# A change to a kernel

A Trainium2 kernel in Tile. Each change is traced through the code before it is run; then its result is given, and at the end why.

## The inputs

From the reference program:

~~~python
kernel_name = 'mk_cond_seq_d2_seqx_r2_ed7e4c'
~~~

The reference program's inputs, by name, type and shape:

~~~text
x: float32 [128, 128, 1024]
itok_B_1_2: int32 [128]
L0_cond_W_down: float32 [3, 1024, 512]
L0_cond_b_down: float32 [3, 512]
L0_cond_W_up: float32 [3, 512, 1024]
L0_cond_b_up: float32 [3, 1024]
L0_cond_gamma: float32 [3, 1024]
L0_cond_beta: float32 [3, 1024]
L1_cond_W_down: float32 [3, 1024, 512]
L1_cond_b_down: float32 [3, 512]
L1_cond_W_up: float32 [3, 512, 1024]
L1_cond_b_up: float32 [3, 1024]
L1_cond_ln_w: float32 [3, 1024]
L1_cond_ln_b: float32 [3, 1024]
~~~

## The kernel

This version passes the check below.

~~~python
import heapq
import itertools
from contextlib import ExitStack
import concourse.bass as bass
import concourse.tile as tile
from concourse import mybir
from concourse.bass import ds, ts
from concourse._compat import with_exitstack
F32 = mybir.dt.float32
I32 = mybir.dt.int32
AF = mybir.ActivationFunctionType
ALU = mybir.AluOpType
ENG = mybir.EngineType
AX = mybir.AxisListType
P = 128
SQ = 32
NQ = P // SQ
LN_EPS = 1e-05
@with_exitstack
def kernel_body(
    ctx: ExitStack,
    tc: tile.TileContext,
    x: bass.AP,
    itok: bass.AP,
    layers: list,
    out: bass.AP,
):
    nc = tc.nc
    B, S, H = x.shape
    R, _, K = layers[0][0].shape
    assert S == P and B == P and H == 2 * K and R == 3
    NPAIR = (B - R + 1) // 2
    W = H
    FIRST = ["B11", "B21", "T3", "B22", "T1", "T2", "T4"]
    ORDER = ["B11", "B21", "T2", "T1", "T3", "B22", "T4"]
    const = ctx.enter_context(tc.tile_pool(name="const", bufs=1))
    wpool = ctx.enter_context(tc.tile_pool(name="weights", bufs=1))
    work = ctx.enter_context(tc.tile_pool(name="work", bufs=2))
    small = ctx.enter_context(tc.tile_pool(name="small", bufs=3))
    psum = ctx.enter_context(tc.tile_pool(name="psum", bufs=2, space=bass.MemoryType.PSUM))
    dram = ctx.enter_context(tc.tile_pool(name="mid", bufs=1, space=bass.MemoryType.DRAM))
    NI = NPAIR + 1
    hd = [dram.tile([2, S, K], F32, tag=f"hd{n}", name=f"hd{n}") for n in range(NI)]
    mid = [dram.tile([2, S, H], F32, tag=f"mid{n}", name=f"mid{n}") for n in range(NI)]
    scratch = {
        (layer, up): {
            t: dram.tile([P, R, W], F32, tag=f"{t}_{layer}{up}", name=f"{t}_{layer}{up}")
            for t in ("T1", "T2", "T3", "T4")
        }
        for layer in range(2)
        for up in (0, 1)
    }
    def flat(tag, bufs, name, size=2048):
        return work.tile([P, size], F32, tag=tag, name=name, bufs=bufs)
    def block_rows(layer, up, name, q, r):
        w = layers[layer][2 if up else 0]
        rows, cols = w.shape[1] // NQ, w.shape[2] // 2
        k, n = int(name[1]) - 1, int(name[2]) - 1
        src = w[r, ds(q * rows + k * rows // 2, rows // 2), ts(n, cols)]
        return src.rearrange("(j i) c -> i j c", i=SQ)
    def load_block(dst, layer, up, name, roles):
        cols = layers[layer][2 if up else 0].shape[2] // 2
        for q in range(NQ):
            for k, r in enumerate(roles):
                nc.sync.dma_start(
                    dst[ts(q, SQ), k].rearrange("p (j c) -> p j c", c=cols),
                    block_rows(layer, up, name, q, r),
                )
    def weight_tile(name):
        return wpool.tile([P, R, W], F32, tag="w", name=name, bufs=8)
    def table(v, tag):
        t = wpool.tile([P, R, H], F32, tag=tag, name=tag)[:, :, 0 : v.shape[1]]
        nc.scalar.dma_start(t, v.rearrange("(o r) n -> o r n", o=1).to_broadcast((P, R, v.shape[1])))
        return t
    def bias_table(v, tag):
        n = v.shape[1] // 2
        t = table(v, tag)
        nc.vector.tensor_tensor(t[:, :, n:], t[:, :, n:], t[:, :, 0:n], ALU.subtract)
        return t
    def first_weights():
        t = {}
        for name in ("B11", "B21", "B12", "B22"):
            t[name] = weight_tile(name + "_00")
            load_block(t[name], 0, 0, name, range(R))
        return t
    def first_sums(t):
        for name in ("T1", "T2", "T4"):
            t[name] = weight_tile(name + "_00")
        for r in range(R):
            nc.vector.tensor_tensor(t["T1"][:, r], t["B12"][:, r], t["B11"][:, r], ALU.subtract)
            nc.vector.tensor_tensor(t["T2"][:, r], t["B22"][:, r], t["T1"][:, r], ALU.subtract)
        for r in range(R):
            nc.vector.tensor_tensor(t["B12"][:, r], t["B22"][:, r], t["B12"][:, r], ALU.subtract)
            nc.vector.tensor_tensor(t["T4"][:, r], t["B21"][:, r], t["T2"][:, r], ALU.subtract)
        t["T3"] = t.pop("B12")
    def load_later(layer, up, r):
        u = wpool.tile([P, 3, W], F32, tag="bu", name="sums_u")
        v = wpool.tile([P, 3, W], F32, tag="gamma", name="sums_v")
        for k, name in enumerate(("B11", "B12", "B22")):
            load_block(u[:, k : k + 1], layer, up, name, [r])
        load_block(v[:, 0:1], layer, up, "B21", [r])
        return u, v
    def later_sums(layer, up, r, u, v):
        nc.vector.tensor_tensor(v[:, 1], u[:, 1], u[:, 0], ALU.subtract)
        nc.vector.tensor_tensor(v[:, 2], u[:, 2], v[:, 1], ALU.subtract)
        nc.vector.tensor_tensor(u[:, 1], u[:, 2], u[:, 1], ALU.subtract)
        nc.vector.tensor_tensor(v[:, 0], v[:, 0], v[:, 2], ALU.subtract)
        for name, src in (("T1", v[:, 1]), ("T2", v[:, 2]), ("T3", u[:, 1]), ("T4", v[:, 0])):
            nc.sync.dma_start(scratch[layer, up][name][:, r], src)
    def load_weight(t, layer, up, name):
        t[name] = weight_tile(f"{name}_{layer}{up}")
        if name[0] == "B":
            load_block(t[name], layer, up, name, range(R))
        else:
            nc.sync.dma_start(t[name], scratch[layer, up][name])
    area = flat("s", 3, "sorting", 1792)
    used = [0]
    def f32(shape, name):
        n = 1
        for k in shape[1:]:
            n *= k
        piece = area[:, used[0] : used[0] + n]
        used[0] += n
        assert used[0] <= 1152
        if len(shape) == 3:
            piece = piece.rearrange("p (a b) -> p a b", b=shape[2])
        return piece
    def clamped(raw, shape, name):
        low = f32(shape, name)
        nc.vector.tensor_scalar(low, raw, float(-R), float(R - 1), ALU.max, ALU.min)
        wrap = f32(shape, name)
        nc.vector.tensor_scalar(wrap, low, 0.0, float(R), ALU.is_lt, ALU.mult)
        nc.vector.tensor_tensor(low, low, wrap, ALU.add)
        return low
    raw_row = const.tile([P, B], I32, name="raw_row")
    nc.sync.dma_start(raw_row, itok.rearrange("(o b) -> o b", o=1).to_broadcast((P, B)))
    raw_col = const.tile([P, 1], I32, name="raw_col")
    nc.sync.dma_start(raw_col, itok.rearrange("(b o) -> b o", o=1))
    weights = first_weights()
    iota_i = const.tile([P, B], I32, name="iota_i")
    nc.gpsimd.iota(iota_i, [[1, B]], base=0, channel_multiplier=0)
    iota_c = const.tile([P, 1], I32, name="iota_c")
    nc.gpsimd.iota(iota_c, [[0, 1]], base=0, channel_multiplier=1)
    iota_row, iota_col = f32([P, B], "iota_row"), f32([P, 1], "iota_col")
    nc.vector.tensor_copy(iota_row, iota_i)
    nc.vector.tensor_copy(iota_col, iota_c)
    mhalf = const.tile([P, 2], F32, name="mhalf")
    nc.vector.memset(mhalf, -0.5)
    eps = const.tile([P, 1], F32, name="eps")
    nc.vector.memset(eps, LN_EPS)
    role_row = clamped(raw_row, [P, B], "role_row")
    role_col = clamped(raw_col, [P, 1], "role_col")
    eq, lower = f32([P, B], "eq"), f32([P, B], "lower")
    nc.vector.tensor_scalar(eq, role_row, role_col, None, ALU.is_equal)
    nc.vector.tensor_scalar(lower, iota_row, iota_col, None, ALU.is_lt)
    nc.vector.tensor_tensor(lower, lower, eq, ALU.mult)
    rank = f32([P, 1], "rank")
    nc.vector.tensor_reduce(rank, lower, AX.X, ALU.add)
    count = f32([P, R], "count")
    hit = f32([P, B], "hit")
    for r in range(R):
        nc.vector.tensor_scalar(hit, role_row, float(r), None, ALU.is_equal)
        nc.vector.tensor_reduce(count[:, r : r + 1], hit, AX.X, ALU.add)
    count_i = const.tile([P, R], I32, name="count_i")
    nc.vector.tensor_copy(count_i, count)
    odd_i = const.tile([P, R], I32, name="odd_i")
    nc.vector.tensor_scalar(odd_i, count_i, 1, None, ALU.bitwise_and)
    odd, even = f32([P, R], "odd"), f32([P, R], "even")
    nc.vector.tensor_copy(odd, odd_i)
    nc.vector.tensor_tensor(even, count, odd, ALU.subtract)
    own = f32([P, 3], "own")
    nc.vector.memset(own, 0.0)
    pref = f32([P, R, 3], "pref")
    nc.vector.memset(pref, 0.0)
    sel = f32([P, R], "sel")
    for r in range(R):
        nc.vector.tensor_copy(pref[:, r, 0:1], even[:, r : r + 1])
        if r:
            nc.vector.tensor_tensor(
                pref[:, r, 1:2], pref[:, r - 1, 1:2], even[:, r - 1 : r], ALU.add
            )
            nc.vector.tensor_tensor(
                pref[:, r, 2:3], pref[:, r - 1, 2:3], odd[:, r - 1 : r], ALU.add
            )
        nc.vector.tensor_scalar(sel[:, r : r + 1], role_col, float(r), None, ALU.is_equal)
        nc.vector.scalar_tensor_tensor(
            own, pref[:, r], sel[:, r : r + 1], own, ALU.mult, ALU.add
        )
    slot, left, move = f32([P, 1], "slot"), f32([P, 1], "left"), f32([P, 1], "move")
    nc.vector.tensor_tensor(slot, own[:, 1:2], rank, ALU.add)
    nc.vector.tensor_tensor(left, rank, own[:, 0:1], ALU.is_ge)
    nc.vector.scalar_tensor_tensor(
        move, own[:, 2:3], float(B - R + 1), slot, ALU.add, ALU.subtract
    )
    nc.vector.scalar_tensor_tensor(slot, move, left, slot, ALU.mult, ALU.add)
    onehot = f32([P, B], "onehot")
    nc.vector.tensor_scalar(onehot, iota_row, slot, None, ALU.is_equal)
    def gathered(col, name):
        wide = f32([P, SQ], name + "_wide")
        nc.vector.tensor_copy(wide, col.to_broadcast((P, SQ)))
        ps = psum.tile([P, 512], F32, tag="a", name=name + "_ps", bufs=2)
        nc.tensor.matmul(ps[0:SQ, 0:B], wide, onehot, start=True, stop=True)
        t = const.tile([1, B], I32, name=name)
        nc.vector.tensor_copy(t, ps[0:1, 0:B])
        return t
    zero = area[:, 1152:1792]
    nc.gpsimd.memset(zero, 0.0)
    for t in ("b", "e"):
        for k in range(3):
            ps = psum.tile([P, 512], F32, tag=t, name=f"{t}_{k}", bufs=3)
            nc.tensor.matmul(ps, zero[:, 0:P], zero[:, P:640], start=True, stop=True)
    perm = gathered(iota_col, "perm")
    role = gathered(role_col, "role")
    def reg(t, s, engines, top):
        return nc.values_load(
            t[0:1, s : s + 1],
            engines=engines,
            min_val=0,
            max_val=top,
            skip_runtime_bounds_check_because="computed on the chip, always in this range",
        )
    def roles(n, engines):
        if n < NPAIR:
            r = reg(role, 2 * n, engines, R - 1)
            return [r, r]
        return [reg(role, 2 * n + s, engines, R - 1) for s in range(2)]
    def samples(n, engine):
        return [reg(perm, 2 * n + s, [engine], B - 1) for s in range(2)]
    def quartered(t, srcs):
        for s, src in enumerate(srcs):
            n = src.shape[-1] // NQ
            for q in range(NQ):
                nc.sync.dma_start(
                    t[s][ts(q, SQ)], src[:, ts(q, n)].rearrange("(a t) c -> t a c", t=SQ)
                )
    def x_of(layer, n, engine):
        if layer:
            return [mid[n][s] for s in range(2)]
        return [x[ds(i, 1)].rearrange("o s h -> (o s) h") for i in samples(n, engine)]
    def winograd_sums(dst, a):
        half = a.shape[2] // 2
        a11, a12, a21, a22 = (a[:, i, ts(k, half)] for i in range(2) for k in range(2))
        nc.gpsimd.tensor_tensor(dst[:, 1], a11, a21, ALU.subtract)
        nc.gpsimd.tensor_tensor(a21, a21, a22, ALU.add)
        nc.gpsimd.tensor_tensor(dst[:, 0], a21, a11, ALU.subtract)
        nc.gpsimd.tensor_tensor(dst[:, 2], a12, dst[:, 0], ALU.subtract)
    def product(ps, a, w, r, cols, start=False):
        n = a.shape[1]
        for j in range(n):
            nc.tensor.matmul(
                ps[:, 0:cols],
                a[:, j],
                w[:, ds(r, 1), ts(j, cols)],
                start=start and j == 0,
                stop=j == n - 1,
                skip_group_check=True,
            )
    BANKS = {"b": 3, "a": 2, "e": 3}
    def bank(t, tag):
        return psum.tile([P, 512], F32, tag=t, name=f"{t}{tag}", bufs=BANKS[t])
    def seeded(t, tag, bias, r, cols):
        ps = bank(t, tag)
        k = "be".index(t)
        nc.scalar.copy(ps[:, 0:cols], bias[:, ds(r, 1), ts(k, cols)].rearrange("p o n -> p (o n)"))
        return ps
    def item_products(item, cols):
        n, a, w, rr, sums = item.n, item.a, item.w, item.rr, item.sums
        half = a.shape[2] // 2
        A = lambda i, k: a[:, i, ts(k, half)]
        ps = {}
        seed = lambda t, key, r: ps.update({key: seeded(t, item.tag, item.bias, r, cols)})
        if n < NPAIR:
            r = rr[0]
            def s1():
                product(ps["b"], A(0, 0), w["B11"], r, cols)
                item.begin(0, 0, ps["b"])
            def s2():
                ps["a"] = bank("a", item.tag)
                product(ps["a"], A(0, 1), w["B21"], r, cols, True)
                item.end(0, 0, ps["a"])
            def s3():
                product(ps["b"], sums[:, 0], w["T2"], r, cols)
                item.begin(0, 1, ps["b"])
            def s4():
                product(ps["e"], A(1, 0), w["T1"], r, cols)
                item.begin(1, 1, ps["e"])
            def s5():
                product(ps["b"], sums[:, 1], w["T3"], r, cols)
                item.end(1, 1, ps["b"])
            def s6():
                product(ps["e"], sums[:, 2], w["B22"], r, cols)
                item.end(0, 1, ps["e"])
            def s7():
                product(ps["b"], A(1, 1), w["T4"], r, cols)
                item.whole(1, 0, ps["b"])
            steps = [(2 * i, f) for i, f in enumerate((s1, s2, s3, s4, s5, s6, s7))]
            return steps + [(-4, lambda: seed("b", "b", r)), (1.5, lambda: seed("e", "e", r))]
        def left_over(s):
            r = rr[s]
            def t1():
                product(ps[s, "b"], A(s, 0), w["B11"], r, cols)
                item.begin(s, 1, ps[s, "b"])
                product(ps[s, "b"], A(s, 1), w["B21"], r, cols)
                item.whole(s, 0, ps[s, "b"])
            def t2():
                product(ps[s, "e"], A(s, 0), w["T1"], r, cols)
                product(ps[s, "e"], A(s, 1), w["B22"], r, cols)
                item.end(s, 1, ps[s, "e"])
            return [
                (6 * s - 4, lambda: seed("b", (s, "b"), r)),
                (6 * s - 1, lambda: seed("e", (s, "e"), r)),
                (6 * s, t1),
                (6 * s + 3, t2),
            ]
        return left_over(0) + left_over(1)
    class Down:
        LOAD, REST, PREPARE = -11.9, -11.8, -8.8
        def __init__(self, layer, n, w, tables):
            self.layer, self.n, self.w, self.bias = layer, n, w, tables[0]
            self.tag = f"d{layer}_{n}"
        def load(self):
            self.xq = [
                flat("q", 4, f"xq{self.tag}_{s}", H).rearrange("p (a c) -> p a c", a=NQ)
                for s in range(2)
            ]
            quartered(self.xq, x_of(self.layer, self.n, ENG.SP))
        def load_rest(self):
            pass
        def prepare(self):
            self.a = flat("t", 3, "xT" + self.tag).rearrange("p (s j c) -> p s j c", s=2, c=P)
            for s in range(2):
                nc.vector.transpose(
                    self.a[:, s].rearrange("p j (a t) -> p j a t", t=SQ),
                    self.xq[s].rearrange("p a (j i) -> p j a i", i=SQ),
                )
            self.sums = None
            if self.n < NPAIR:
                self.sums = flat("s", 3, "S" + self.tag, 1792)[:, 0:1536].rearrange(
                    "p (m j c) -> p m j c", m=3, c=P
                )
                winograd_sums(self.sums, self.a)
            self.rr = roles(self.n, [ENG.PE, ENG.Activation])
        def products(self):
            return [(0 if self.n < NPAIR else -0.5, self.first)] + item_products(self, K // 2)
        def first(self):
            self.h = flat("h", 2, "h" + self.tag, K * 2).rearrange("p (s n) -> p s n", s=2)
        def part(self, s, k):
            return self.h[:, s, ts(k, K // 2)]
        def begin(self, s, k, ps):
            nc.scalar.copy(self.part(s, k), ps[:, 0 : K // 2])
        def end(self, s, k, ps):
            y = self.part(s, k)
            nc.vector.tensor_tensor(y, ps[:, 0 : K // 2], y, ALU.add)
            nc.scalar.activation(y, y, AF.Gelu)
        def whole(self, s, k, ps):
            nc.scalar.activation(self.part(s, k), ps[:, 0 : K // 2], AF.Gelu)
        def finish(self):
            at = 12.5
            return [(at, lambda: nc.scalar.dma_start(hd[self.n].rearrange("s p n -> p s n"), self.h))]
    class Up:
        LOAD, REST, PREPARE = -11.5, -7, -5.5
        def __init__(self, layer, n, w, tables):
            self.layer, self.n, self.w, self.tables = layer, n, w, tables
            self.bias = tables[0]
            self.tag = f"u{layer}_{n}"
        def load(self):
            self.hq = flat("q", 4, "hq" + self.tag, H).rearrange(
                "p (s a c) -> p s a c", s=2, a=NQ
            )
            quartered([self.hq[:, s] for s in range(2)], [hd[self.n][s] for s in range(2)])
        def load_rest(self):
            self.x = flat("t", 3, "x" + self.tag).rearrange("p (s n) -> p s n", s=2)
            for s, src in enumerate(x_of(self.layer, self.n, ENG.SP)):
                nc.sync.dma_start(self.x[:, s], src)
        def prepare(self):
            both = flat("s", 3, "hT" + self.tag, 1792)
            self.a = both[:, 0:1024].rearrange("p (s j c) -> p s j c", s=2, c=P)
            for s in range(2):
                nc.vector.transpose(
                    self.a[:, s].rearrange("p j (a t) -> p j a t", t=SQ),
                    self.hq[:, s].rearrange("p a (j i) -> p j a i", i=SQ),
                )
            self.sums = None
            if self.n < NPAIR:
                self.sums = both[:, 1024:1792].rearrange("p (m j c) -> p m j c", m=3, c=P)
                winograd_sums(self.sums, self.a)
            self.rr = roles(self.n, [ENG.PE, ENG.DVE, ENG.Pool, ENG.Activation])
            self.stat = small.tile([P, 2, 2], F32, tag="stat", name="stat" + self.tag)
        def products(self):
            return item_products(self, H // 2)
        def part(self, s, k):
            return self.x[:, s, ts(k, H // 2)]
        def begin(self, s, k, ps):
            y = self.part(s, k)
            nc.vector.tensor_tensor(y, ps, y, ALU.add)
        def end(self, s, k, ps):
            y = self.part(s, k)
            nc.vector.scalar_tensor_tensor(
                y, ps, 1.0, y, ALU.mult, ALU.add, accum_out=self.stat[:, s, k : k + 1]
            )
        whole = end
        def finish(self):
            steps = []
            for s in range(2):
                t = (10.4 if self.n < NPAIR else 6 * s + 3.4) if s == 0 else 12.4
                one = lambda n: small.tile([P, 2], F32, tag=n, name=n + self.tag, bufs=6)
                box = {}
                row = lambda k, s=s: self.tables[k][:, ds(self.rr[s], 1), :].rearrange(
                    "p o n -> p (o n)"
                )
                def squares(s=s, box=box, one=one):
                    part, box["m"], box["v"] = one("part"), one("mean"), one("var")
                    nc.scalar.mul(part, self.stat[:, s], -1.0 / H)
                    m, v = box["m"][:, 0:1], box["v"][:, 0:1]
                    nc.scalar.activation(m, part[:, 0:1], AF.Identity, bias=part[:, 1:2])
                    box["o"] = flat("q", 4, f"o{self.tag}_{s}", H)
                    nc.scalar.activation(box["o"], self.x[:, s], AF.Square, bias=m, accum_out=v)
                    nc.scalar.activation(v, v, AF.Identity, bias=eps, scale=1.0 / H)
                    nc.gpsimd.tensor_tensor(v, v, mhalf[:, 0:1], ALU.pow)
                def scaled(s=s, box=box, row=row):
                    nc.vector.scalar_tensor_tensor(
                        box["o"], self.x[:, s], box["m"][:, 0:1], row(1), ALU.add, ALU.mult
                    )
                def stored(s=s, box=box, row=row):
                    o, v = box["o"], box["v"][:, 0:1]
                    if s == 0:
                        nc.scalar.mul(o, o, v)
                        nc.gpsimd.tensor_tensor(o, o, row(2), ALU.add)
                    else:
                        nc.vector.scalar_tensor_tensor(o, o, v, row(2), ALU.mult, ALU.add)
                    if self.layer == 0:
                        dst = mid[self.n][s]
                    else:
                        i = reg(perm, 2 * self.n + s, [ENG.SP], B - 1)
                        dst = out[ds(i, 1)].rearrange("o s h -> (o s) h")
                    nc.sync.dma_start(dst, o)
                steps += [(t, squares), (t + 1.3, scaled), (t + 3.1, stored)]
            return steps
    SLOTS = 7
    events = []
    count_ = itertools.count()
    def at(time, step):
        heapq.heappush(events, (time, next(count_), step))
    bd = [bias_table(layers[0][1], "beta")]
    first_sums(weights)
    state = {(0, 0): (weights, bd)}
    later = [(layer, up, r) for layer, up in ((0, 1), (1, 0), (1, 1)) for r in range(R)]
    phases = [(0, 0), (0, 1), (1, 0), (1, 1)]
    def begin(ph):
        layer, up = ph
        v = layers[layer]
        if up:
            state[ph] = ({}, [bias_table(v[3], "bu"), table(v[4], "gamma")])
        else:
            state[ph] = ({}, [bias_table(v[1], "bu")])
    def move_bias(ph):
        state[ph] = (state[ph][0], [bias_table(layers[ph[0]][1], "beta")])
    def make(ph, n, box):
        layer, up = ph
        box["item"] = (Up if up else Down)(layer, n, *state[ph])
    sequence = list(range(NPAIR // 2)) + [NPAIR] + list(range(NPAIR // 2, NPAIR))
    for k, ph in enumerate(phases):
        for m, n in enumerate(sequence):
            base = SLOTS * (k * NI + m)
            box = {}
            kind = Up if ph[1] else Down
            at(base + kind.LOAD, lambda ph=ph, n=n, box=box: (make(ph, n, box), box["item"].load()))
            at(base + kind.REST, lambda box=box: box["item"].load_rest())
            def go(box=box, base=base):
                item = box["item"]
                item.prepare()
                for time, step in item.products() + item.finish():
                    at(base + time, step)
            at(base + kind.PREPARE, go)
            if ph == (1, 0) and m == NI // 2:
                at(base, lambda: move_bias((1, 0)))
        if k + 1 < len(phases):
            nxt = phases[k + 1]
            at(base - 2 * SLOTS, lambda nxt=nxt: begin(nxt))
            if nxt[1]:
                end = base + 2 * SLOTS - 1
                at(end, lambda nxt=nxt: state[nxt][1].append(table(layers[nxt[0]][5], "beta")))
            names = FIRST if k == 0 else ORDER
            for i, name in enumerate(ORDER):
                free = 2 * ORDER.index(names[i - 1]) if i else -SLOTS
                at(base + free + 0.75, lambda nxt=nxt, name=name: load_weight(state[nxt][0], *nxt, name))
    for i, job in enumerate(later):
        uv = []
        at(SLOTS * (4 + 2 * i) + 0.25, lambda job=job, uv=uv: uv.extend(load_later(*job)))
        at(SLOTS * (5 + 2 * i) + 0.25, lambda job=job, uv=uv: later_sums(*job, *uv))
    while events:
        heapq.heappop(events)[2]()
_INS = [
    "x", "itok_B_1_2",
    "L0_cond_W_down", "L0_cond_b_down", "L0_cond_W_up", "L0_cond_b_up", "L0_cond_gamma", "L0_cond_beta",
    "L1_cond_W_down", "L1_cond_b_down", "L1_cond_W_up", "L1_cond_b_up", "L1_cond_ln_w", "L1_cond_ln_b",
]
def kernel(**inputs):
    import numpy as _np
    import concourse.bacc as _bacc
    import concourse.tile as _tile
    from concourse import mybir as _mybir
    from concourse.bass_utils import run_bass_kernel_spmd as _run
    nc = _bacc.Bacc("TRN2", target_bir_lowering=False, num_devices=1)
    arrays, args = {}, []
    for name in _INS:
        a = _np.ascontiguousarray(inputs[name])
        arrays[f"in_{name}_dram"] = a
        args.append(nc.dram_tensor(f"in_{name}_dram", a.shape, _mybir.dt.from_np(a.dtype), kind="ExternalInput").ap())
    shape = inputs["x"].shape
    out = nc.dram_tensor("out_0_dram", shape, F32, kind="ExternalOutput").ap()
    with _tile.TileContext(nc) as tc:
        kernel_body(tc, args[0], args[1], [args[2:8], args[8:14]], out)
    r = _run(nc, [arrays], core_ids=[0])
    return r.results[0]["out_0_dram"]
~~~

## The check

Each version is built for the chip and then run in the instruction-level simulator with its race detector on. The run must end, and the outputs must be finite and agree with the reference within bounds. A version can fail by a data race, a semaphore race, a deadlock, NaN or inf, wrong values, a read of memory that it has not written, or a refusal by the build. The simulator fills memory that was never written with NaN and refuses most reads of bytes that still belong to an earlier tile. Tile gives a tile its slot at its first write; tiles of one tag take their slots in the order in which the code first writes them, while other ready work may be reordered; a deadlock over slots is found when the kernel is built. The race detector takes semaphore waits and drains, with what follows from them, as order. Queue order serves between TensorE's matmuls and transposes, except in the row-tile case below; on another engine it does not order a compute instruction's write after an earlier compute instruction's read, whatever the distance. It also counts as data races, when nothing orders them, two engines on one PSUM bank and 32-partition quadrant, reads included; two matmuls from different row tiles of one tiling mode into one bank and quadrant; and two Pool instructions in which different Q7 cores both read or both write the same 16 partitions, the cores being counted from each operand's start partition. A wait on an engine's compute instruction covers its earlier compute instructions. Most reads of SBUF or PSUM bytes last written under another tensor's name are refused, padding included.

## Change 1, to the kernel above

~~~diff
--- before.py
+++ after.py
@@ -12,6 +12,7 @@
 ALU = mybir.AluOpType
 ENG = mybir.EngineType
 AX = mybir.AxisListType
+IN_ORDER = mybir.DependencyInfo(mybir.DependencyClass.NoSync, mybir.DependencyReason.DATA)
 P = 128
 SQ = 32
 NQ = P // SQ
@@ -488,8 +489,17 @@
         uv = []
         at(SLOTS * (4 + 2 * i) + 0.25, lambda job=job, uv=uv: uv.extend(load_later(*job)))
         at(SLOTS * (5 + 2 * i) + 0.25, lambda job=job, uv=uv: later_sums(*job, *uv))
+    issued = {}
+    traced = nc.cur_bb.bb.instructions
     while events:
-        heapq.heappop(events)[2]()
+        step = heapq.heappop(events)[2]
+        before = len(traced)
+        step()
+        for i in traced[before:]:
+            last = issued.get(i.engine)
+            if last is not None:
+                tc.add_manual_dep(i, last.name, IN_ORDER, reason="order of the steps")
+            issued[i.engine] = i
 _INS = [
     "x", "itok_B_1_2",
     "L0_cond_W_down", "L0_cond_b_down", "L0_cond_W_up", "L0_cond_b_up", "L0_cond_gamma", "L0_cond_beta",
~~~

### Trace

1. Hunks, in order.
 - Hunk 1 adds `IN_ORDER`, a NoSync/DATA dependency record. It touches no buffer.
 - Hunk 2 rewrites the event loop. It takes `traced = nc.cur_bb.bb.instructions`, runs each step, and for each newly traced instruction `i` calls `tc.add_manual_dep(i, last.name, IN_ORDER, ...)`, where `last` is the previous one on the same engine. No tile, bank, tag, shape or index changes, but every engine's event instructions become a chain.

2. Direction of the edge. `issued[i.engine] = i` is set after the call, so `last` is always traced earlier. The edge makes `i` follow `last`; it cannot name itself or a later instruction. The chain alone is acyclic. NoSync adds no semaphore wait, and data waits stay Tile's own. Instructions traced before the loop, such as `first_sums(weights)`, are outside the chain. Operands are unchanged.

3. What the chain removes. Before, ready work could overtake an instruction waiting for a slot. Now a first write waiting for a slot holds back everything traced later on its engine. Question: is any tile first written, in trace order, before the last reader of the tile whose slot it needs, with that reader on the same engine? Each tag needs the event times. H = 1024, K = 512, NPAIR = 63, NI = 64, SLOTS = 7.

4. Tag "w", 8 slots, 7 live in phase 0. The last item has base 441. `load_weight` runs at 434.75 (B11, spare slot), 441.75 (B21), 443.75 (T2), 445.75 (T4), 447.75 (B22), 449.75 (T1) and 451.75 (T3). Matmul steps at 441, 443, 445, 447, 449 and 451 each free one weight beforehand. Even if slots rotated in allocation order, the SP load at 445.75 would wait for T3's matmul at 449. PE up to 449 needs B11 of the next phase (434.75) and item loads traced before 445.75. No cycle.

5. Tags "bu" and "gamma" during `later`. Loads run at 7*(4+2i)+0.25 and sums at 7*(5+2i)+0.25. For i=0 these are 28.25 and 35.25; for i=8, 140.25 and 147.25. The next load starts a slot after the previous sums, so it closes.

6. `begin` for k=0. It runs at 441-14 = 427. The earlier "bu" and "gamma" tiles were last used at 147.25. The "beta" table of phase (0,1) is appended at 441+13 = 454, after the last seed from the old "beta" at 442.5. Closed.

7. `begin` for k=1. The last base is 7*127 = 889, so `begin((1, 0))` runs at 875 and executes `bias_table(v[1], "bu")`. Its first write is `nc.scalar.dma_start(t, ...)` on Activation. The pool has `bufs=1`, so it needs the slot of phase (0,1)'s `bias_table(v[3], "bu")`.
 That old table is `tables[0]`, hence `self.bias` of every Up item, read by `nc.scalar.copy(ps[:, 0:cols], bias[...])`, also on Activation. The seeds are at base-4 and base+1.5. For base 875 the "e" seed is at 876.5; for 882 they are 878 and 883.5; for 889 they are 885 and 890.5. All are traced after 875.

8. Following it. The DMA at 875 cannot get its slot until the old "bu" tile is released, which depends on all its accessors, the copy at 890.5 included. That copy is chained on Activation behind the copy at 885 and so on back to the DMA at 875. Each waits for the other. In the old loop the copies could be scheduled ahead of the blocked DMA; the new edges forbid exactly that. No other slot exists for the tag.

9. Remaining places. `begin((1, 1))` at 7*191-14 = 1323 finds "bu" idle, since `move_bias` moved items to "beta" around m=32, and "gamma" last read in phase (0,1). `move_bias` takes "beta" long after phase (0,1) ended. These close. NoSync edges remove no waits, so no new race is indicated.

10. Weighing. The edges give no new data or bounds fault. The Activation cycle over tag "bu" holds on every schedule, and slot allocation at build meets it before any simulation. One reservation is that the printed lines do not show whether `traced` is the list Tile appends to; the code's use of it indicates so. The forecast is a slot deadlock found at build.

Verdict before the run: it deadlocks (chance of passing: 6 in 100).

### Result

The version deadlocked.

~~~text
DeadlockException: Deadlock detected!
Tile bu_10415 (needed by I-10416, InstDMACopy from kernel.py::74) is waiting for a slot of tag 'bu' (without tag= or offset=, a tile's tag is its name) of pool 'weights' (bufs=1); all of that tag's slots are held by bu_5097.
If the tiles on a line above must be live at the same time, raise bufs= for their tag or give some of them another tag.
  line 522, in kernel: with _tile.TileContext(nc) as tc:
~~~

## Trying a fix

Steps 7 and 8 found it: bu_10415 is the table that `begin((1, 0))` makes, I-10416 its load, bu_5097 the Up bias. The same slip hides in tag "t": Down's transpose at 896-8.8 = 887.2 precedes `scaled` at 888.7, three inputs being live. Both first writes must move later.

~~~diff
--- before.py
+++ after.py
@@ -270,5 +270,5 @@
         A = lambda i, k: a[:, i, ts(k, half)]
         ps = {}
-        seed = lambda t, key, r: ps.update({key: seeded(t, item.tag, item.bias, r, cols)})
+        seed = lambda t, key, r: ps.update({key: seeded(t, item.tag, item.tables[0], r, cols)})
         if n < NPAIR:
             r = rr[0]
@@ -316,7 +316,7 @@
         return left_over(0) + left_over(1)
     class Down:
-        LOAD, REST, PREPARE = -11.9, -11.8, -8.8
+        LOAD, REST, PREPARE = -11.9, -11.8, -7.2
         def __init__(self, layer, n, w, tables):
-            self.layer, self.n, self.w, self.bias = layer, n, w, tables[0]
+            self.layer, self.n, self.w, self.tables = layer, n, w, tables
             self.tag = f"d{layer}_{n}"
         def load(self):
@@ -454,5 +454,5 @@
             state[ph] = ({}, [bias_table(v[3], "bu"), table(v[4], "gamma")])
         else:
-            state[ph] = ({}, [bias_table(v[1], "bu")])
+            state[ph] = ({}, [])
     def move_bias(ph):
         state[ph] = (state[ph][0], [bias_table(layers[ph[0]][1], "beta")])
@@ -482,4 +482,6 @@
                 end = base + 2 * SLOTS - 1
                 at(end, lambda nxt=nxt: state[nxt][1].append(table(layers[nxt[0]][5], "beta")))
+            else:
+                at(base + 1.75, lambda nxt=nxt: state[nxt][1].append(bias_table(layers[nxt[0]][1], "bu")))
             names = FIRST if k == 0 else ORDER
             for i, name in enumerate(ORDER):
~~~

The "bu" table is now traced at 890.75, after its predecessor's last seed at 890.5 and before the first new seed at 892. Down prepares at 888.8, after `scaled` at 888.7, so "t" holds three. Tag "q" reaches exactly four of four between 887.4 and 888.5. Tags "s" and "w" also close. The main remaining risk is a fault later in the run that the build stop hid; it seems small. Chance of passing: 84 in 100.

The patched version passed the check.

The run confirms the five edits together, without a chip; the `PREPARE` edit was not run alone, so the "t" slip rests on the event times. The patch cures the fault and keeps the chain, giving up earlier bias loading and Down preparation. "Both first writes must move later": for "t", a last read before 887.2 would also do. Four "q" tiles recur at 894.4 to 895.5 and 901.4 to 902.5.

## Why change 1 failed

A slot is free only once all accessors of its tile have finished, so under the chain a first write has to be traced after the last reader that it would otherwise hold back. The slot rule comes from the language and the message, the edges from the code. Before the change, ready copies could overtake the waiting DMA; that freedom protected these lines. By the event times, the same rule covers "t" on Vector.

On a chip. The build stops while the instructions are being ordered, so no program exists and nothing reaches a chip.

The trace in hindsight. The forecast was right, and steps 7 and 8 decided it. Step 9 holds for the tables it names: the last item made before `move_bias` at 1120 has base 1127, so it last reads "bu" at 1128.5, well before 1323. Under its heading of remaining places it leaves out the work tags, though step 3 asks for each tag; "t" needs a fourth slot at 887.2. The reservation in step 10 is settled by the deadlock, which shows the edges took effect. The patched version deals with both tags.

To carry over. When a change pins each engine's instructions to trace order, check every tag, whatever its slot count, for a first write traced before the last readers of the tile it replaces, above all where phases of different timing meet and both are on the same engine.
